# Routed expert feed-forward, windowed head-gated attention, second routed expert feed-forward

A Trainium2 kernel in raw Bass, and a series of changes to it. Each change is traced through the code, then its result is given.

The kernel normalises 32 tiles of 128 tokens, chooses one of eight experts per token, and scatters the rows into expert blocks in `rows_d`, and for the second feed-forward in `late_rows_d`. `ffn(0, ...)` and `ffn(1, ...)` walk those blocks in pairs: the sync engine loads rows, the tensor engine multiplies, the vector and scalar engines apply relu and square. Between the two, a loop over `B` batches computes four dense windowed heads on the tensor engine and twelve short-window heads elementwise, with keys shifted through `k_d`. Each engine runs its own program, and only counting semaphores such as `cleared_s`, `ones_s`, `att_w_s`, `cent_s` and `bias_s` order them. The GpSimd engine clears buffers at the start, then scatters, gathers and shares the elementwise work.

## The inputs

The reference program's inputs, by name, type and shape:

~~~text
L0_attn_x: float32 [8, 512, 128]
L0_attn_Wqk: float32 [128, 256]
L0_attn_bqk: float32 [256]
L0_attn_Wgate: float32 [128, 16]
L0_attn_bgate: float32 [16]
L0_attn_Wproj: float32 [128, 128]
L0_attn_bproj: float32 [128]
L0_ffn_router_w: float32 [8, 128]
L0_ffn_expert_fc: float32 [8, 128, 512]
L0_ffn_expert_proj: float32 [8, 128, 512]
~~~

## The kernel

This version passes the check below. Parts that the changes do not touch are left out, as marked.

~~~python
import concourse.bass as bass
from concourse import mybir
from contextlib import ExitStack
B, T, C = 8, 512, 128
N_TILES = B * T // 128
N_HEADS, HEAD = 16, 8
WINDOWS = [max(4, 128 // 2 ** h) for h in range(N_HEADS)]
DENSE = 4
LIGHT = N_HEADS - DENSE
LC = LIGHT * HEAD
SHIFTS = 4
E, HID = 8, 512
KT = HID // 128
SEG = ((slice(0, 12), slice(12, N_TILES)), (slice(0, 20), slice(20, N_TILES)))
SEG_TILES = [[s.stop - s.start for s in segs] for segs in SEG]
MOST = max(max(n) for n in SEG_TILES)
NBS = [[n + E - 1 for n in ns] for ns in SEG_TILES]
BLOCK0 = [(0, n[0]) for n in NBS]
NB = sum(NBS[0])
SCALE = HEAD ** -0.5
EPS = 1e-5
BIG = 1e30
NP = NB // 2
CROSS = [n[0] // 2 for n in NBS]
HV = HEAD + 1
LQ, DK, LK = 0, LC, LC + DENSE * HV
GL = LK + LC
QKG = GL + N_HEADS
UNITS = 7
RG = 2
GROUPS = N_TILES // RG
LN1 = (slice(0, 6), slice(6, 12), slice(12, 22), slice(22, N_TILES))
LN2 = (slice(0, 12), slice(12, 20), slice(20, N_TILES))
LN_TILES = max(s.stop - s.start for s in (*LN1, *LN2))
OUT_BANK = (2, 6)
ROW = 2 * C + 1
NO_TOKEN = 2.0
PAD = 8
PREV = [min(w, 128) for w in WINDOWS[:DENSE]]
SCORE_AT = []
for h in range(DENSE):
    SCORE_AT.append((h // 2, 0 if h % 2 == 0 else 128 + PREV[h - 1]))
BANK_COLS = [sum(128 + PREV[h] for h in (0, 1)), sum(128 + PREV[h] for h in (2, 3))]
SLOTS = DENSE + 2
SIDE = [0, 128 - PREV[1], 0, PREV[2]]
P_SLOT = (0, 1, 3, 4, 5, 2)
CONST = {"ident": 128, "below": 128, "first_of_ties": E, "block_no": max(max(n) for n in NBS), "full_blocks": MOST,
# ... lines 48 to 52 left out
CONST_COLS = _at
SOON = CONST_AT["mask_first"][0]
def macaron(nc, x_in, w_qkg, b_qkg, w_q4, w_k4, b_q4, b_k4, w_proj, b_proj, w_router, w_fc, w_out, consts, out):
    f32, bf16, i32, u32 = mybir.dt.float32, mybir.dt.bfloat16, mybir.dt.int32, mybir.dt.uint32
    ALU, ACT, AX = mybir.AluOpType, mybir.ActivationFunctionType, mybir.AxisListType
    ds = bass.ds
    ctx = ExitStack()
    with ctx:
        def sb(name, shape, dt=f32):
            return ctx.enter_context(nc.sbuf_tensor(name, shape, dt))
        def sem(name):
            return ctx.enter_context(nc.semaphore(name))
        bank = [ctx.enter_context(nc.psum_tensor(f"bank{i}", [128, 512], f32)) for i in range(8)]
# ... lines 66 to 69 left out
        P = late[:, N_TILES * C:].rearrange("p (u s k) -> p u s k", u=2, k=128)
# ... lines 71 to 91 left out
        def const(name):
            a, b = CONST_AT[name]
            return cst[:, a:b]
# ... lines 95 to 141 left out
        PT = sb("PT", [128, 2, SLOTS, 128])
# ... lines 143 to 153 left out
        rows_d = nc.dram_tensor("rows_d", [NB * 128, C], f32, kind="Internal")
        late_rows_d = nc.dram_tensor("late_rows_d", [NB * 128, ROW], f32, kind="Internal")
        y_d = nc.dram_tensor("y_d", [NB * 128, C], f32, kind="Internal")
        k_d = nc.dram_tensor("k_d", [PAD + B * T, LC], f32, kind="Internal")
# ... lines 158 to 228 left out
        FILL = 8
        EARLY_OUT = 6
        LATE = ((0, 8), (8, NBS[1][0]), (NBS[1][0], NB))
        def placed(f, h):
            return sum(SEG_TILES[g][h] for g in range(f + 1))
        def probs_after(i, n):
            return 16 * i + 4 + 2 * n
        def batch(i):
            return slice(4 * i, 4 * i + 4)
        def len_of(tiles):
            return tiles.stop - tiles.start
        def runs(lo, hi, alone):
            cuts = sorted({lo, hi, *(c for a in alone for c in (a, a + 1) if lo <= c <= hi)})
            return list(zip(cuts, cuts[1:]))
        def ahead(i, n, k):
            i, n = i + (n + k) // UNITS, (n + k) % UNITS
            return (i, n) if i < B else None
        def unit(n):
            if n == 0:
                return 0, [(h, h * 128, 128) for h in range(DENSE)]
            t, k = (n + 1) // 2, (n - 1) % 2
            return t, [(h, SCORE_AT[h][1], 128 + PREV[h]) for h in (2 * k, 2 * k + 1)]
        def slots(n):
            return range(1, DENSE + 1) if n == 0 else range(3) if n % 2 else range(3, SLOTS)
        block = ctx.enter_context(nc.Block())
        def normalise_batch(eng, i):
            eng.wait_ge(rstd_s, len(SEG[0]) + 1 + [4 * i < tiles.stop for tiles in LN2].index(True))
            if i:
                eng.wait_ge(a_px_s, i)
            eng.tensor_tensor(xb[:, :, :], xn[:, ds(i * 4, 4), :],
                              rstd[:, ds(i * 4, 4)].unsqueeze(2).to_broadcast([128, 4, C]), ALU.mult).then_inc(xb_s, 1)
        def light_products(eng, i, u):
            lq = qkg[:, u, :, LQ:LQ + LC]
            eng.wait_ge(ks_s[u], (i // 2 + 1) * 32 * SHIFTS)
            if i:
                eng.wait_ge(lsc_s, i)
            eng.tensor_tensor(prod4[:, :, :, :], ks4[:, u, :, :, :],
                              lq[:, :, 0:HEAD].unsqueeze(1).to_broadcast([128, SHIFTS, 4, HEAD]), ALU.mult)
            eng.tensor_tensor(prod[:, :, :, :], ks[:, u, :, :, :],
                              lq.unsqueeze(1).to_broadcast([128, SHIFTS, 4, LC]), ALU.mult).then_inc(lprod_s, 1)
        def light_parts(eng, i, u):
            eng.wait_ge(lp_s, i + 1)
            eng.tensor_tensor(part4[:, :, :, :].rearrange("p s t d -> p (s t) d"),
                              ks4[:, u, :, :, :].rearrange("p s t d -> p (s t) d"),
                              pl4[:, 0:SHIFTS, :, 0].rearrange("p s t -> p (s t)").unsqueeze(2).to_broadcast(
                                  [128, SHIFTS * 4, HEAD]), ALU.mult)
            eng.tensor_tensor(part[:, :, :, :].rearrange("p s t (h d) -> p (s t h) d", d=HEAD),
                              ks[:, u, :, :, :].rearrange("p s t (h d) -> p (s t h) d", d=HEAD),
                              pl4[:, SHIFTS:, :, :].rearrange("p s t h -> p (s t h)").unsqueeze(2).to_broadcast(
                                  [128, SHIFTS * 4 * LIGHT, HEAD]), ALU.mult).then_inc(lpart_s, 1)
        def normalise(eng, f, r, tiles):
            eng.wait_ge(rstd_s, r)
            eng.wait_ge(rt_px_s, GROUPS * f + tiles.stop // RG)
            eng.tensor_tensor(xn[:, tiles, :], xn[:, tiles, :],
                              rstd[:, tiles].unsqueeze(2).to_broadcast([128, len_of(tiles), C]), ALU.mult).then_inc(norm_s, 1)
        @block.sync
        def _(sp):
            for n, tiles in enumerate(LN1):
                sp.dma_start(x[:, tiles, :], x_v[:, tiles, :]).then_inc(x_in_s[n], 16)
                if n == 0:
                    sp.dma_start(cst[:, 0:SOON], consts[:, 0:SOON]).then_inc(const_s, 16)
                    sp.dma_start(wr[:, :], w_router).then_inc(route_w_s, 16)
            sp.dma_start(cst[:, SOON:], consts[:, SOON:]).then_inc(late_const_s, 16)
            sp.wait_ge(cleared_s, 1)
            for k in range(2):
                sp.dma_start(rows_d[k * NP * 128:(k + 1) * NP * 128, :].rearrange("(p n) c -> p n c", p=128),
                             yg[:, 0:NP, :]).then_inc(zero_s, 16)
            sp.dma_start(k_d[0:PAD, :], yg[0:PAD, 0, 0:LC]).then_inc(zero_s, 16)
            sp.dma_start(fc[:, :, :], w_fc.rearrange("e d h -> d e h")).then_inc(ffn_w_s, 16)
            sp.dma_start(wo[:, :, :, :].rearrange("p e k d -> p (e k) d"),
                         w_out.rearrange("e (k p) d -> p (e k) d", p=128)).then_inc(ffn_w_s, 16)
            for dst, src in ((wqkg, w_qkg), (bqkg, b_qkg.to_broadcast([128, QKG - DENSE]))):
                sp.dma_start(dst[:, 0:DK], src[:, 0:DK]).then_inc(att_w_s, 16)
                sp.dma_start(dst[:, DK:LK].rearrange("p (h d) -> p h d", d=HV)[:, :, 0:HEAD],
                             src[:, LC:LC + DENSE * HEAD].rearrange("p (h d) -> p h d", d=HEAD)).then_inc(att_w_s, 16)
                sp.dma_start(dst[:, LK:QKG], src[:, LC + DENSE * HEAD:QKG - DENSE]).then_inc(att_w_s, 16)
            for dst, src in ((wq4, w_q4), (wk4, w_k4), (bq4, b_q4), (bk4, b_k4), (wproj, w_proj)):
                sp.dma_start(dst[:, :], src).then_inc(att_w_s, 16)
            sp.dma_start(bproj[:, :], b_proj.to_broadcast([128, C])).then_inc(att_w_s, 16)
            def load(f, j):
                src = late_rows_d[ds(j * 256, 256), 0:C] if f else rows_d[ds(j * 256, 256), :]
                sp.dma_start(xs[:, :, :], src.rearrange("(u p) c -> p u c", p=128)).then_inc(ld_s, 16)
            def load_late(f, k):
                if f:
                    a, b = LATE[k]
                    sp.dma_start(xid[:, a:b, :], late_rows_d[a * 128:b * 128, C:].rearrange("(n p) c -> p n c", p=128)
                                 ).then_inc(xid_s[k], 16)
            def store(f, j, v):
                if f:
                    return
                sp.wait_ge(y_s, 2 * j + v + 1)
                sp.dma_start(y_d[ds(j * 256 + v * 128, 128), :], ys[:, v, :]).then_inc(st_s[v], 16)
            def ffn(f):
                def step(j, first=False, last=False):
                    if not first:
                        store(f, j - 1, 1)
                    if not last:
                        sp.wait_ge(px_s, j + (NP * f + 2))
                        load(f, j + 2)
                    store(f, j, 0)
                sp.wait_ge(scat_s[0], 16 * placed(f, 0))
                load(f, 0)
                load_late(f, 0)
                sp.wait_ge(px_s, NP * f + 1)
                load(f, 1)
                load_late(f, 1)
                step(0, first=True)
                with sp.Fori(1, CROSS[f] - 2) as j:
                    step(j)
                sp.wait_ge(scat_s[1], 16 * placed(f, 1))
                load_late(f, 2)
                with sp.Fori(CROSS[f] - 2, NP - 2) as j:
                    step(j)
                step(NP - 2, last=True)
                step(NP - 1, last=True)
                store(f, NP - 1, 1)
            def keys(i, u):
                sp.wait_ge(qkg_s, 2 * i + 2)
                sp.dma_start(k_d[ds(i * T + PAD, T), :].rearrange("(t p) c -> p t c", p=128),
                             qkg[:, u, :, LK:LK + LC]).then_inc(kw_s, 16)
                sp.wait_ge(kw_s, i * 16 + 16)
                for s in range(SHIFTS):
# ... lines 351 to 357 left out
                for h in range(1, DENSE):
                    sp.dma_start(v_side[SIDE[h]:SIDE[h] + PREV[h], u, :, (h - 1) * HV:(h - 1) * HV + HEAD],
                                 qkg[128 - PREV[h]:128, u, 0:3, DK + h * HV:DK + h * HV + HEAD]
                                 ).then_inc(v_side_s[u], 16)
            ffn(0)
            sp.wait_ge(zero_s, 48)
            sp.wait_ge(no_row_s, 1)
            for i in range(B):
                keys(i, i % 2)
                a, b = i * FILL, min((i + 1) * FILL, NB)
                if a < b:
                    sp.dma_start(late_rows_d[a * 128:b * 128, :].rearrange("(p n) c -> p n c", p=128),
                                 no_token.unsqueeze(1).to_broadcast([128, b - a, ROW])).then_inc(no_token_s, 16)
            ffn(1)
            sp.wait_ge(out_s, 16 * NB)
        @block.gpsimd
        def _(pool):
            pool.memset(yg[:, 0:NP, :], 0.0).then_inc(cleared_s, 1)
            pool.memset(ones[:, :], 1.0).then_inc(cleared_s, 1)
            pool.memset(P[:, :, :, :], 0.0).then_inc(cleared_s, 1)
            pool.memset(v_side[:, :, :, :], 0.0).then_inc(cleared_s, 1)
            pool.memset(sc[:, :, :, :], -BIG).then_inc(cleared_s, 1)
            for w, last in ((wqkg, 0.0), (bqkg, 1.0)):
                pool.memset(w[:, DK:LK].rearrange("p (h d) -> p h d", d=HV)[:, :, HEAD:HV], last).then_inc(cleared_s, 1)
            pool.wait_ge(cleared_s, 7)
            for h in range(1, DENSE):
                if h > 1:
                    pool.wait_ge(ones_s, h - 1)
                pool.memset(v_side[SIDE[h]:SIDE[h] + PREV[h], :, :, h * HV - 1:h * HV], 1.0).then_inc(ones_s, 1)
            pool.wait_ge(ones_s, DENSE - 1)
            def scatter(f, h, tiles, steps):
                pool.wait_ge(norm_s, steps)
                pool.wait_ge(slot_s, 2 * f + h + 1)
                for t in range(tiles.start, tiles.stop):
                    pool.indirect_dma_start(
                        out=(late_rows_d if f else rows_d)[:, :],
                        out_offset=bass.IndirectOffsetOnAxis(ap=slot[:, t:t + 1].bitcast(u32), axis=0),
                        in_=rows[:, t, :] if f else xn[:, t, :], in_offset=None).then_inc(scat_s[h], 16)
            def put_out(blocks):
                for b in blocks:
                    pool.wait_ge(y_s, 2 * NP + b + 1)
                    pool.indirect_dma_start(
                        out=out_rows, out_offset=bass.IndirectOffsetOnAxis(ap=xid[:, b, C:C + 1].bitcast(u32), axis=0),
                        in_=xid[:, b, 0:C], in_offset=None, bounds_check=B * T - 1, oob_is_err=False).then_inc(out_s, 16)
            def gather(h):
                for v in range(2):
                    pool.wait_ge(st_s[v], 16 * (CROSS[0] + 1 if h == 0 else NP))
                for t in range(SEG[0][h].start, SEG[0][h].stop):
                    pool.indirect_dma_start(
                        out=yg[:, t, :], out_offset=None, in_=y_d[0:(BLOCK0[0][h] + NBS[0][h]) * 128, :],
                        in_offset=bass.IndirectOffsetOnAxis(ap=slot[:, t:t + 1].bitcast(u32), axis=0)
                    ).then_inc(gath_s[t // 4], 16)
            def squares(n, tiles):
                pool.wait_ge(cent_s, n + 1)
                pool.wait_ge(var_s, n)
                pool.tensor_tensor(sq[:, 0:len_of(tiles), :], xn[:, tiles, :], xn[:, tiles, :], ALU.mult).then_inc(sq_s, 1)
            def centre(tiles):
                pool.wait_ge(mean_s, 1)
                pool.tensor_tensor(xn[:, tiles, :], x[:, tiles, :],
                                   rowsum[:, tiles].unsqueeze(2).to_broadcast([128, len_of(tiles), C]), ALU.add
                                   ).then_inc(cent_s, 1)
            def add_output_bias(n, tiles):
                pool.wait_ge(att_w_s, 16 * 12)
                pool.wait_ge(cent_s, n + 1)
                pool.tensor_tensor(x[:, tiles, :], x[:, tiles, :],
                                   bproj[:, :].unsqueeze(1).to_broadcast([128, len_of(tiles), C]), ALU.add).then_inc(bias_s, 1)
            def window(i):
                if i > 0:
                    light_products(pool, i, i % 2)
                if i + 2 < B:
                    normalise_batch(pool, i + 2)
                if i == 1:
                    centre(LN2[2])
                    squares(6, LN2[2])
                if 3 <= i < 7:
# ... lines 433 to 455 left out
        def _(act):
            act.preload_act_table(ACT.Exp)
            def squares(n, tiles, at=0):
                act.wait_ge(cent_s, n + 1)
                if at == 0 and n:
                    act.wait_ge(var_s, n)
                act.activation(sq[:, at:at + len_of(tiles), :], xn[:, tiles, :], ACT.Square).then_inc(sq_s, 1)
# ... lines 463 to 474 left out
            def copy_rows(f, j, v):
                if v == 0:
                    act.wait_ge(px_s, j + (NP * f + 1))
                act.activation(xT[:, v, :], bank[5][:, v * 128:(v + 1) * 128], ACT.Copy).then_inc(xT_s, 1)
            its_expert = [act.alloc_register(f"expert_of_block{v}") for v in range(2)]
            def load_expert(j, v):
                act.reg_load(its_expert[v], expert[0:1, ds(2 * j + v, 1)])
            def copy_weights(v):
                e = act.snap(its_expert[v], min_val=0, max_val=E - 1)
                act.activation(fcb[:, v, :], fc[:, ds(e, 1), :].rearrange("p e h -> p (e h)"), ACT.Copy)
            def squares_of(f, j, v):
                act.wait_ge(r_s, 2 * j + (2 * NP * f + v + 1))
                block_h = hT[:, v, :, :].rearrange("p k c -> p (k c)")
                act.activation(block_h, block_h, ACT.Square).then_inc(hT_s, 1)
            def ffn_step(f, j, left=2):
                if left == 0:
                    squares_of(f, j, 0)
                    squares_of(f, j, 1)
                    return
                act.wait_ge(h_s, 2 * j + (2 * NP * f + 1))
                copy_weights(0)
# ... lines 496 to 504 left out
            def ffn(f, work, before=()):
                for v in range(2):
                    load_expert(0, v)
                    if f and v:
                        act.wait_ge(proj_s, B)
                    copy_weights(v)
                load_expert(1, 0)
                for w in before:
                    w()
                for v in range(2):
                    copy_rows(f, 0, v)
                for lo, hi in runs(0, NP - 2, work):
                    for w in work.get(lo, ()):
                        w()
                    if hi > lo + 1:
                        with act.Fori(lo, hi) as j:
                            ffn_step(f, j)
                    else:
                        ffn_step(f, lo)
                ffn_step(f, NP - 2, left=1)
                ffn_step(f, NP - 1, left=0)
            def copy_batch(i):
                act.wait_ge(a_px_s, i + 1)
                act.activation(xnT[:, i % 2, :], bank[6][:, :], ACT.Copy).then_inc(a_xT_s, 1)
            def copy_queries(i, heads):
                act.wait_ge(q_s, i + 1)
                for h in heads:
                    act.activation(qT[:, i % 2, h, :], bank[7][:, :], ACT.Identity, bias=bq4s[:, h:h + 1],
                                   scale=const("head_scale")[:, h:h + 1]).then_inc(qkT_s, 1)
            def copy_keys(i):
                act.wait_ge(k_s, i + 1)
                act.activation(kT[:, i % 2, :], bank[6][:, :], ACT.Identity, bias=bk4[:, 0:1]).then_inc(qkT_s, 1)
            def dense_probs(i, n):
                act.wait_ge(nmax_s, UNITS * i + n + 1)
# ... lines 539 to 557 left out
            def light_probs(i):
                act.wait_ge(lsc_s, i + 1)
                act.activation(pl[:, :], scm[:, :], ACT.Exp, scale=SCALE).then_inc(lp_s, 1)
            def gates(i):
                act.wait_ge(gl_s, i + 1)
                act.activation(ge[:, i % 2, :, :], gl[:, :, :], ACT.Exp).then_inc(ge_s, 1)
            def copy_gated(i):
                act.wait_ge(gp_s, i + 1)
                act.activation(gT, bank[6][:, :], ACT.Copy).then_inc(gT_s, 1)
# ... lines 567 to 593 left out
            for g in range(GROUPS):
                for n in (2, 3):
                    if RG * g == LN1[n].start:
                        squares(n, LN1[n])
                route_copy(0, g, (6, 7))
            act.wait_ge(late_const_s, 16)
            act.activation(identb[:, :], ident, ACT.Copy).then_inc(masks_s, 1)
            a, b_ = CONST_AT["mask_first"][0], CONST_AT["mask_rest"][1]
            act.activation(maskb[:, :], cst[:, a:b_], ACT.Copy).then_inc(masks_s, 1)
            act.wait_ge(slot_s, 1)
            act.wait_ge(ffn_w_s, 32)
            ffn(0, {CROSS[0] - 2: [lambda: act.wait_ge(slot_s, 2)]})
            act.wait_ge(att_w_s, 16 * 12)
            act.activation(bq4s[:, :], bq4[:, :], ACT.Copy, scale=SCALE).then_inc(bq_s, 1)
            copy_batch(0)
            act.wait_ge(bq_s, 1)
            copy_queries(0, range(DENSE))
            copy_keys(0)
            gates(0)
            dense_probs(0, 0)
            for i in range(B):
                for n in range(UNITS):
                    slot_of(i, n)
            copy_gated(B - 1)
            route_copy(1, 12, (2, 4))
# ... lines 619 to 624 left out
        def _(dve):
            steps = [0]
            def step(ins):
                steps[0] += 1
                ins.then_inc(step_s, 1)
                dve.wait_ge(step_s, steps[0])
            def row_sums(tiles):
                step(nc.vector.tensor_reduce(rowsum[:, tiles], x[:, tiles, :], AX.X, ALU.add))
            def means(tiles):
                nc.vector.tensor_scalar(rowsum[:, tiles], rowsum[:, tiles], -1.0 / C, None, ALU.mult).then_inc(mean_s, 1)
            def over_c(a, tiles):
                return a[:, tiles].unsqueeze(2).to_broadcast([128, tiles.stop - tiles.start, C])
            def centre(tiles, more=False):
                ins = nc.vector.scalar_tensor_tensor(xn[:, tiles, :], over_c(rowsum, tiles), -1.0 / C,
                                                     x[:, tiles, :], ALU.mult, ALU.add)
                if not more:
                    ins.then_inc(cent_s, 1)
            def sum_squares(n, tiles, at, more=False):
                dve.wait_ge(sq_s, n + 1)
                ins = nc.vector.tensor_reduce(var[:, tiles], sq[:, at:at + len_of(tiles), :], AX.X, ALU.add)
                if not more:
                    ins.then_inc(var_s, 1)
            def variance(n, tiles):
                sum_squares(n, tiles, 0)
            def root_guess(n, tiles):
                dve.wait_ge(var_s, n + 1)
                step(nc.vector.tensor_scalar(var[:, tiles], var[:, tiles], 1.0 / C, EPS, ALU.mult, ALU.add))
                step(nc.vector.tensor_scalar(rstd[:, tiles].bitcast(i32), var[:, tiles].bitcast(i32),
                                             -0.5, float(0x5f3759df), ALU.mult, ALU.add))
            def root_step(tiles, last=False):
                near = newton[:, 0:len_of(tiles)]
                step(nc.vector.tensor_tensor(near, rstd[:, tiles], rstd[:, tiles], ALU.mult))
                step(nc.vector.scalar_tensor_tensor(near, near, -0.5, var[:, tiles], ALU.mult, ALU.mult))
                root = nc.vector.scalar_tensor_tensor(rstd[:, tiles], near, 1.5, rstd[:, tiles], ALU.add, ALU.mult)
                if last:
                    root.then_inc(rstd_s, 1)
                else:
                    step(root)
            def spread(n, tiles):
                root_guess(n, tiles)
                for k in range(3):
                    root_step(tiles, last=k == 2)
            def choose(f, h, b):
                k = SEG_TILES[f][h]
                logits = bank[b][:, 512 - k * E:].rearrange("p (t e) -> p t e", e=E)
                def along(ap):
                    return ap.unsqueeze(2).to_broadcast([128, k, E])
                dve.wait_ge(logit_s, GROUPS * f + SEG[f][h].stop // RG)
                step(nc.vector.tensor_reduce(top[:, 0:k], logits, AX.X, ALU.max))
                step(nc.vector.tensor_tensor(tied[:, 0:k, :], logits, along(top[:, 0:k]), ALU.is_equal))
                step(nc.vector.tensor_tensor(tied[:, 0:k, :], tied[:, 0:k, :],
                                             const("first_of_ties").unsqueeze(1).to_broadcast([128, k, E]), ALU.mult))
                step(nc.vector.tensor_reduce(top2[:, 0:k], tied[:, 0:k, :], AX.X, ALU.max))
                nc.vector.tensor_tensor(hot[:, 0:k, :], tied[:, 0:k, :], along(top2[:, 0:k]),
                                        ALU.is_equal).then_inc(hot_s, 1)
            def by_expert(a, k):
                return a[:, 0:E * k].rearrange("p (e t) -> p e t", e=E)
            def count_blocks(f, h, b):
                k = SEG_TILES[f][h]
# ... lines 684 to 688 left out
                step(nc.vector.tensor_tensor(n_tok[:, :], by_expert(upto, k)[:, :, k - 1], by_expert(before, k)[:, :, 0],
                                             ALU.subtract))
                step(nc.vector.tensor_tensor(by_expert(over, k), n_tok[:, :].unsqueeze(2).to_broadcast([128, E, k]),
                                             const("full_blocks")[:, 0:k].unsqueeze(1).to_broadcast([128, E, k]), ALU.is_gt))
                step(nc.vector.tensor_reduce(n_blk[:, :], by_expert(over, k), AX.X, ALU.add))
# ... lines 694 to 715 left out
            def relu(f, j, v):
                dve.wait_ge(h_s, 2 * j + (2 * NP * f + v + 1))
                nc.vector.tensor_scalar(hT[:, v, :, :].rearrange("p k c -> p (k c)"), bank[v][:, :], 0.0, None,
                                        ALU.max).then_inc(r_s, 1)
# ... lines 720 to 737 left out
            def ffn(f, work):
                for lo, hi in runs(0, NP, {0, 1, *work}):
                    if hi > lo + 1:
                        with dve.Fori(lo, hi) as j:
                            ffn_step(f, j)
                    else:
                        between, after = work.get(lo, ((), ()))
                        ffn_step(f, lo, lo == 0, lo == 1, between)
                        for w in after:
                            w()
                copy_out(f, NP - 1, 1)
# ... lines 749 to 754 left out
            def add_bias(i, k):
                dve.wait_ge(qkg_p_s, 2 * i + k + 1)
                nc.vector.tensor_tensor(qkg[:, i % 2, 2 * k:2 * k + 2, :],
                                        bank[5][:, 0:2 * QKG].rearrange("p (t c) -> p t c", t=2),
                                        bqkg[:, :].unsqueeze(1).to_broadcast([128, 2, QKG]), ALU.add).then_inc(qkg_s, 1)
            def dense_max(i, n):
                dve.wait_ge(s_s, UNITS * i + n + 1)
# ... lines 762 to 785 left out
            def gate_logits(i):
# ... lines 787 to 790 left out
                step(nc.vector.tensor_reduce(gmax[:, :], g, AX.X, ALU.max))
                nc.vector.tensor_tensor(gl[:, :, :], g, gmax[:, :].unsqueeze(2).to_broadcast([128, 4, N_HEADS]),
                                        ALU.subtract).then_inc(gl_s, 1)
            def over_d(a):
                return a.unsqueeze(a.ndim).to_broadcast(list(a.shape) + [HEAD])
            def light_outputs(i):
                dve.wait_ge(lpart_s, i + 1)
# ... lines 798 to 803 left out
            def gate(i):
                u = i % 2
                dve.wait_ge(ge_s, i + 1)
                step(nc.vector.tensor_reduce(gsum[:, :], ge[:, u, :, :], AX.X, ALU.add))
                nc.vector.tensor_tensor(dg[:, :, DENSE:], den[:, :, :], gsum[:, :].unsqueeze(2).to_broadcast([128, 4, LIGHT]), ALU.mult)
                dve.wait_ge(pv_s, 4 * i + 4)
                dense = bank[4][:, 0:4 * DENSE * HV].rearrange("p (t h d) -> p t h d", t=4, d=HV)
                step(nc.vector.tensor_tensor(dg[:, :, 0:DENSE], dense[:, :, :, HEAD],
                                             gsum[:, :].unsqueeze(2).to_broadcast([128, 4, DENSE]), ALU.mult))
                step(nc.vector.reciprocal(rc[:, :, :], dg[:, :, :]))
                step(nc.vector.tensor_tensor(fac[:, :, :], ge[:, u, :, :], rc[:, :, :], ALU.mult))
# ... lines 815 to 822 left out
            def attended(i):
                dve.wait_ge(proj_s, i + 1)
                dve.wait_ge(bias_s, 1 if i < LN2[0].stop // 4 else 2)
                nc.vector.tensor_tensor(x[:, ds(i * 4, 4), :], bank[7][:, :].rearrange("p (t c) -> p t c", t=4),
                                        x[:, ds(i * 4, 4), :], ALU.add).then_inc(att_s, 1)
            def half_attended(i):
                dve.wait_ge(att_s, i)
# ... lines 830 to 863 left out
                    if n == 5:
                        gate_logits(i + 1)
                if n == 4 - early:
                    light_scores(i)
                if i >= 2:
                    if n == (4 if i == 2 else 2) and i + 1 < B:
                        variance(7 + i - 2, batch(i - 2))
                    if n == (6 if i == 2 else 5) and i < 6:
                        spread(7 + i - 2, batch(i - 2))
                if (i, n) in besides:
                    besides[i, n]()
            dve.wait_ge(const_s, 16)
            dve.wait_ge(cleared_s, 7)
            dve.wait_ge(x_in_s[0], 16)
            row_sums(LN1[0])
            centre(LN1[0])
            dve.wait_ge(x_in_s[1], 16)
            row_sums(LN1[1])
            centre(LN1[1])
            dve.wait_ge(x_in_s[2], 16)
            row_sums(LN1[2])
            centre(LN1[2])
            sum_squares(0, LN1[0], 0)
            sum_squares(1, LN1[1], LN1[0].stop)
            spread(1, SEG[0][0])
# ... lines 889 to 904 left out
            def add_early(i):
                return lambda: residual(batch(i), i + 1)
            def sum_early(i):
                return lambda: row_sums(batch(i))
            def centre_early(i):
                return lambda: centre(batch(i), more=i < 2)
            def squares_early(i):
                return lambda: sum_squares(4, batch(i), 4 * i, more=i < 2)
            def root_early(last=False):
                return lambda: root_step(LN2[0], last)
            ffn(0, {NP - 8: ([add_early(0)], [add_early(1)]),
                    NP - 7: ([add_early(2)], [sum_early(0)]),
                    NP - 6: ([sum_early(1)], [sum_early(2)]),
                    NP - 5: ([centre_early(0)], [centre_early(1)]),
                    NP - 4: ([centre_early(2)], ()),
                    NP - 3: ((), [squares_early(0)]),
                    NP - 2: ([squares_early(1)], [squares_early(2)]),
                    NP - 1: ([lambda: root_guess(4, LN2[0]), root_early()], [root_early(), root_early(last=True)])})
            nc.vector.memset(no_token, NO_TOKEN).then_inc(no_row_s, 1)
            nc.vector.tensor_copy(token.bitcast(i32), const("token"))
            dve.wait_ge(att_w_s, 16 * 12)
            dve.wait_ge(late_const_s, 16)
            add_bias(0, 0)
            normalise_batch(nc.vector, 1)
            add_bias(0, 1)
            gate_logits(0)
            dense_max(0, 0)
            dense_max(0, 1)
            for i in range(B):
                for n in range(UNITS):
                    slot_of(i, n)
            last = SEG[1][1]
            spread(11, batch(4))
            normalise(nc.vector, 1, len(SEG[0]) + len(LN2) + 5, batch(4))
# ... lines 939 to 946 left out
            def late_loaded(k):
                return lambda: dve.wait_ge(xid_s[k], 16)
            def root_late(last_step=False):
                return lambda: root_step(last, last_step)
            choose(1, 1, 2)
            ffn(1, {0: ([late_loaded(0)], ()),
                    1: ((), [lambda: root_guess(14, last), root_late()]),
                    2: ([root_late()], [root_late(True)]),
                    3: ([lambda: count_blocks(1, 1, 2)], [lambda: place_blocks(1, 1)]),
# ... lines 956 to 958 left out
        def _(pe):
            def route_turn(f, g, banks):
                m = GROUPS * f + g
                if f == 0:
                    pe.wait_ge(cent_s, 1 + [RG * g < tiles.stop for tiles in LN1].index(True))
                else:
                    pe.wait_ge(cent_s, len(LN1) + len(LN2) + 1 + RG * g // 4)
                if f == 1 and RG * g == SEG[1][1].start:
                    pe.wait_ge(slot_s, 3)
                if m > 1:
                    pe.wait_ge(rt_T_s, m - (banks[0] != banks[1]))
                for k in range(RG):
                    mm = pe.transpose(bank[banks[g % 2]][:, k * 128:(k + 1) * 128], xn[:, RG * g + k, :], ident)
                mm.then_inc(rt_px_s, 1)
# ... lines 973 to 981 left out
            def rank(f, h, b):
                pe.wait_ge(hot_s, 2 * f + h + 1)
                cols = SEG_TILES[f][h] * E
                choice = hot[:, 0:SEG_TILES[f][h], :].rearrange("p t e -> p (t e)")
                pe.matmul(bank[b][:, 0:cols], const("below"), choice, start=True, stop=True)
                pe.matmul(bank[b][:, cols:2 * cols], ones[:, 0:128], choice, start=True, stop=True).then_inc(rank_s, 1)
            def turn_rows(f, j):
                pe.wait_ge(ld_s, (j + (NP * f + 1)) * 16)
                for v in range(2):
                    mm = pe.transpose(bank[5][:, v * 128:(v + 1) * 128], xs[:, v, :], ident)
                mm.then_inc(px_s, 1)
# ... lines 993 to 999 left out
            def second_products(f, j, v):
# ... lines 1001 to 1005 left out
                mm.then_inc(py_s, 1)
            def ffn_step(f, j, first=False, last=False):
                first_products(f, j, 0)
                if first:
# ... lines 1010 to 1016 left out
            def ffn(f, work):
                pe.wait_ge(ffn_w_s, 32)
                turn_rows(f, 0)
                ffn_step(f, 0, first=True)
                for lo, hi in runs(1, NP - 1, work):
                    for w in work.get(lo, ()):
                        w()
                    if hi > lo + 1:
                        with pe.Fori(lo, hi) as j:
                            ffn_step(f, j)
                    else:
                        ffn_step(f, lo)
                for w in work.get(NP - 1, ()):
                    w()
                ffn_step(f, NP - 1, last=True)
                second_products(f, NP - 1, 1)
            def turn_batch(i):
                pe.wait_ge(xb_s, i + 1)
                if i >= 3:
                    pe.wait_ge(gT_s, i - 2)
                for t in range(4):
                    mm = pe.transpose(bank[6][:, t * 128:(t + 1) * 128], xb[:, t, :], ident)
                mm.then_inc(a_px_s, 1)
            def dense_queries(i):
                pe.wait_ge(a_xT_s, i + 1)
                if i >= 3:
                    pe.wait_ge(att_s, i - 2)
                pe.matmul(bank[7][:, :], wq4[:, :], xnT[:, i % 2, :], start=True, stop=True).then_inc(q_s, 1)
            def dense_keys(i):
                pe.matmul(bank[6][:, :], wk4[:, :], xnT[:, i % 2, :], start=True, stop=True).then_inc(k_s, 1)
            def project_tiles(i, k):
                if 2 * i + k:
# ... lines 1049 to 1076 left out
            def outputs(i, t):
# ... lines 1078 to 1082 left out
                u = i % 2
                v = lambda tile, h: qkg[:, u, tile, DK + h * HV:DK + (h + 1) * HV]
                o = lambda h, to: bank[4][:, (t * DENSE + h) * HV:(t * DENSE + to) * HV]
                if t:
                    pe.matmul(o(0, 1), PT[:, t % 2, 0, :], v(t - 1, 0), start=True, stop=False)
# ... lines 1088 to 1100 left out
            def project(i):
                pe.wait_ge(gT_s, i + 1)
                for t in range(4):
                    mm = pe.matmul(bank[7][:, t * 128:(t + 1) * 128], gT[:, t * 128:(t + 1) * 128], wproj[:, :],
                                   start=True, stop=True)
                mm.then_inc(proj_s, 1)
# ... lines 1107 to 1130 left out
                        turn_gated(i - 1)
                    if n == 5:
                        project(i - 1)
                if i >= 2:
                    g, at = 2 * (i - 2), 5 if i + 1 == B else 1
                    if n in (at + 1, at + 2):
                        route_logits(1, g + n - at - 1, 2)
                    if n in (at, at + 1):
                        route_turn(1, g + n - at, (2, 2))
                if (i, n) == (6, 5):
                    rank(1, 0, 2)
            pe.wait_ge(const_s, 16)
            pe.wait_ge(cleared_s, 7)
            pe.wait_ge(route_w_s, 16)
            route_turn(0, 0, (6, 7))
            for g in range(GROUPS):
                if g + 1 < GROUPS:
                    route_turn(0, g + 1, (6, 7))
                route_logits(0, g, 4 if RG * g < SEG[0][0].stop else 3)
                if g == 8:
                    rank(0, 0, 4)
            rank(0, 1, 3)
            ffn(0, {})
            pe.wait_ge(att_w_s, 16 * 12)
            pe.wait_ge(masks_s, 2)
            pe.wait_ge(ones_s, DENSE - 1)
            turn_batch(0)
            dense_queries(0)
            dense_keys(0)
            for k in range(2):
                project_tiles(0, k)
            scores(0, 0)
            scores(0, 1)
            pe.wait_ge(y_s, 2 * NP)
            for i in range(B):
                for n in range(UNITS):
                    slot_of(i, n)
            route_logits(1, 11, 2)
# ... lines 1169 to 1171 left out
            def last_added():
                pe.wait_ge(att_s, B)
# ... lines 1174 to 1178 left out
            last_added()
            ffn(1, {1: [lambda: rank(1, 1, 2)]})
def kernel(**inputs):
    import numpy as np
    import concourse.bacc as bacc
    from concourse import mybir as mb
    from concourse.bass_utils import run_bass_kernel_spmd as run
    a = {k.split("_", 1)[1]: np.ascontiguousarray(v) for k, v in inputs.items()}
    wqk, bqk = a["attn_Wqk"], a["attn_bqk"]
    def spread_heads(w):
        z = np.zeros((w.shape[0], 32 - HEAD), w.dtype)
        return np.concatenate([p for h in range(DENSE) for p in (w[:, h * HEAD:(h + 1) * HEAD], z)], axis=1)
    p = np.arange(128)
    key = np.arange(-128, 128)
    lag = p[:, None] - key[None, :]
    off = [np.where((lag >= 0) & (lag < w), 0.0, -BIG) for w in WINDOWS[:DENSE]]
    o = np.arange(7, -1, -1)
    light = np.where(p[:, None, None] < o[None, :, None], -BIG, np.zeros((128, 8, LIGHT)))
    consts = {
        "ident": np.eye(128), "below": np.triu(np.ones((128, 128)), 1),
        "mask_first": np.concatenate([m[:, 128:] for m in off], axis=1),
        "mask_rest": np.concatenate([m[:, 128 - v:] for m, v in zip(off, PREV)], axis=1),
        "light_mask": light.reshape(128, -1),
        "first_of_ties": np.tile(np.arange(E, 0, -1), (128, 1)),
        "block_no": np.tile(np.arange(max(max(n) for n in NBS)), (128, 1)),
        "full_blocks": np.tile(128 * np.arange(MOST), (128, 1)),
        "token": p[:, None] + 128 * np.arange(N_TILES)[None, :],
        "head_scale": SCALE * (p[:, None] // 32 == np.arange(DENSE)[None, :]),
    }
    consts = np.concatenate([consts[n] for n in CONST], axis=1).astype(np.float32)
    no_bias = np.zeros(HEAD, bqk.dtype)
    b_q4 = np.concatenate([spread_heads(np.concatenate([bqk[h * HEAD:(h + 1) * HEAD] if g == h else no_bias
                                                        for g in range(DENSE)])[None, :]).reshape(128, 1)
                           for h in range(DENSE)], axis=1)
    arrays = {
        "x": a["attn_x"],
        "w_qkg": np.concatenate([wqk[:, DENSE * HEAD:], a["attn_Wgate"]], axis=1),
        "b_qkg": np.concatenate([bqk[DENSE * HEAD:], a["attn_bgate"]])[None, :],
        "w_q4": spread_heads(wqk[:, :C]), "w_k4": spread_heads(wqk[:, C:]),
        "b_q4": b_q4, "b_k4": spread_heads(bqk[None, C:]).reshape(128, 1),
        "w_proj": a["attn_Wproj"], "b_proj": a["attn_bproj"][None, :],
        "w_router": a["ffn_router_w"].T, "w_fc": a["ffn_expert_fc"],
        "w_out": a["ffn_expert_proj"].transpose(0, 2, 1), "consts": consts,
    }
    arrays = {k: np.ascontiguousarray(v) for k, v in arrays.items()}
    nc = bacc.Bacc("TRN2", target_bir_lowering=False, num_devices=1)
    args = [nc.dram_tensor(f"in_{n}", v.shape, mb.dt.from_np(v.dtype), kind="ExternalInput").ap() for n, v in arrays.items()]
    out = nc.dram_tensor("out_rows", (B, T, C), mb.dt.float32, kind="ExternalOutput").ap()
    macaron(nc, *args, out)
    r = run(nc, [{f"in_{n}": v for n, v in arrays.items()}], core_ids=[0])
    return r.results[0]["out_rows"]
~~~

## The check

Each version is built for the chip and then run in the instruction-level simulator with its race detector on. The run must end, and the outputs must be finite and agree with the reference within bounds. A version can fail by a data race (a PSUM bank conflict among them), a semaphore race, a deadlock, NaN or inf, wrong values, a read of memory that it has not written, or a refusal by the build. The simulator fills memory that was never written with NaN and refuses most reads of bytes that still belong to an earlier tile.

## Change 1, to the kernel above

~~~diff
--- before.py
+++ after.py
@@ -377,14 +377,14 @@
             pool.memset(P[:, :, :, :], 0.0).then_inc(cleared_s, 1)
             pool.memset(v_side[:, :, :, :], 0.0).then_inc(cleared_s, 1)
             pool.memset(sc[:, :, :, :], -BIG).then_inc(cleared_s, 1)
-            for w, last in ((wqkg, 0.0), (bqkg, 1.0)):
-                pool.memset(w[:, DK:LK].rearrange("p (h d) -> p h d", d=HV)[:, :, HEAD:HV], last).then_inc(cleared_s, 1)
-            pool.wait_ge(cleared_s, 7)
+            pool.wait_ge(cleared_s, 5)
             for h in range(1, DENSE):
                 if h > 1:
                     pool.wait_ge(ones_s, h - 1)
                 pool.memset(v_side[SIDE[h]:SIDE[h] + PREV[h], :, :, h * HV - 1:h * HV], 1.0).then_inc(ones_s, 1)
-            pool.wait_ge(ones_s, DENSE - 1)
+            for w, last in ((wqkg, 0.0), (bqkg, 1.0)):
+                pool.memset(w[:, DK:LK].rearrange("p (h d) -> p h d", d=HV)[:, :, HEAD:HV], last).then_inc(ones_s, 1)
+            pool.wait_ge(ones_s, DENSE + 1)
             def scatter(f, h, tiles, steps):
                 pool.wait_ge(norm_s, steps)
                 pool.wait_ge(slot_s, 2 * f + h + 1)
@@ -873,7 +873,7 @@
                 if (i, n) in besides:
                     besides[i, n]()
             dve.wait_ge(const_s, 16)
-            dve.wait_ge(cleared_s, 7)
+            dve.wait_ge(cleared_s, 5)
             dve.wait_ge(x_in_s[0], 16)
             row_sums(LN1[0])
             centre(LN1[0])
@@ -1140,7 +1140,7 @@
                 if (i, n) == (6, 5):
                     rank(1, 0, 2)
             pe.wait_ge(const_s, 16)
-            pe.wait_ge(cleared_s, 7)
+            pe.wait_ge(cleared_s, 5)
             pe.wait_ge(route_w_s, 16)
             route_turn(0, 0, (6, 7))
             for g in range(GROUPS):
@@ -1153,7 +1153,7 @@
             ffn(0, {})
             pe.wait_ge(att_w_s, 16 * 12)
             pe.wait_ge(masks_s, 2)
-            pe.wait_ge(ones_s, DENSE - 1)
+            pe.wait_ge(ones_s, DENSE + 1)
             turn_batch(0)
             dense_queries(0)
             dense_keys(0)
~~~

The memsets of the extra columns of `wqkg` and `bqkg` move after the `v_side` ones and count on `ones_s`, with the waits on `cleared_s` and `ones_s` adjusted. Two things are to be checked: whether `add_bias` on the vector engine is ordered after the `bqkg` memset, and whether the increments of `cleared_s` and `ones_s` add up to what each waiter now asks for.

`add_bias` opens with `dve.wait_ge(qkg_p_s, 2 * i + k + 1)` and reads `bank[5]`. The tensor engine calls `project_tiles(0, k)` behind `pe.wait_ge(ones_s, DENSE + 1)`, which covers the `bqkg` memset. `cleared_s` gets five increments (`yg`, `ones`, `P`, `v_side`, `sc`) against waits for 5. `ones_s` gets 3 + 2 = 5 against `DENSE + 1` = 5. Both places hold.

What breaks lies inside the GpSimd queue. The `v_side` memset for h = 3 covers `SIDE[3]:SIDE[3] + PREV[3]`, partitions 32 to 47, and the 128-partition `wqkg` memset follows with no wait.

The Trainium skill's "GPSIMD Engine Reference" says a Q7 core starts the next instruction once its own share is done, whatever the others are doing. Shares count from an instruction's first partition: core 0 writes 32 to 47 in the first memset, core 2 in the second. Core 2 has no share in the first, so it can write there while core 0 still does. Two cores writing the same 16 partitions can corrupt data: a race.

Verdict: it fails with a data race.

Result: the version failed with a data race.

~~~text
RaceCondition: Serialization hazard (Pool instruction with Q7 core 0 writing SBUF partitions 32-47 then Pool instruction with Q7 core 2 writing SBUF partitions 32-47): the earlier instruction is Pool instruction #12 and engine Pool is only synchronized with Pool instructions through #11 when the current instruction issues; two Q7 cores both reading, or both writing, the same 16 SBUF partitions at the same time can corrupt data and hang the Pool engine (seen on trn2 hardware). Make the Pool engine wait for the earlier instruction's completion before it issues the current one.
Earlier instruction:
I-367 :  PL Memset wait:S[side_ones_set]>=2 out=[dt.float32@v_side_set+5210:[[162, 16], [27, 6]]] mode=Const constant=1065353216  update:S[side_ones_set]++1
Current instruction:
[cut]
~~~

## Change 2, to the kernel above

~~~diff
--- before.py
+++ after.py
@@ -297,13 +297,9 @@
             sp.dma_start(fc[:, :, :], w_fc.rearrange("e d h -> d e h")).then_inc(ffn_w_s, 16)
             sp.dma_start(wo[:, :, :, :].rearrange("p e k d -> p (e k) d"),
                          w_out.rearrange("e (k p) d -> p (e k) d", p=128)).then_inc(ffn_w_s, 16)
-            for dst, src in ((wqkg, w_qkg), (bqkg, b_qkg.to_broadcast([128, QKG - DENSE]))):
-                sp.dma_start(dst[:, 0:DK], src[:, 0:DK]).then_inc(att_w_s, 16)
-                sp.dma_start(dst[:, DK:LK].rearrange("p (h d) -> p h d", d=HV)[:, :, 0:HEAD],
-                             src[:, LC:LC + DENSE * HEAD].rearrange("p (h d) -> p h d", d=HEAD)).then_inc(att_w_s, 16)
-                sp.dma_start(dst[:, LK:QKG], src[:, LC + DENSE * HEAD:QKG - DENSE]).then_inc(att_w_s, 16)
-            for dst, src in ((wq4, w_q4), (wk4, w_k4), (bq4, b_q4), (bk4, b_k4), (wproj, w_proj)):
+            for dst, src in ((wqkg, w_qkg), (wq4, w_q4), (wk4, w_k4), (bq4, b_q4), (bk4, b_k4), (wproj, w_proj)):
                 sp.dma_start(dst[:, :], src).then_inc(att_w_s, 16)
+            sp.dma_start(bqkg[:, :], b_qkg.to_broadcast([128, QKG])).then_inc(att_w_s, 16)
             sp.dma_start(bproj[:, :], b_proj.to_broadcast([128, C])).then_inc(att_w_s, 16)
             def load(f, j):
                 src = late_rows_d[ds(j * 256, 256), 0:C] if f else rows_d[ds(j * 256, 256), :]
@@ -377,9 +373,7 @@
             pool.memset(P[:, :, :, :], 0.0).then_inc(cleared_s, 1)
             pool.memset(v_side[:, :, :, :], 0.0).then_inc(cleared_s, 1)
             pool.memset(sc[:, :, :, :], -BIG).then_inc(cleared_s, 1)
-            for w, last in ((wqkg, 0.0), (bqkg, 1.0)):
-                pool.memset(w[:, DK:LK].rearrange("p (h d) -> p h d", d=HV)[:, :, HEAD:HV], last).then_inc(cleared_s, 1)
-            pool.wait_ge(cleared_s, 7)
+            pool.wait_ge(cleared_s, 5)
             for h in range(1, DENSE):
                 if h > 1:
                     pool.wait_ge(ones_s, h - 1)
@@ -417,7 +411,7 @@
                                    rowsum[:, tiles].unsqueeze(2).to_broadcast([128, len_of(tiles), C]), ALU.add
                                    ).then_inc(cent_s, 1)
             def add_output_bias(n, tiles):
-                pool.wait_ge(att_w_s, 16 * 12)
+                pool.wait_ge(att_w_s, 16 * 8)
                 pool.wait_ge(cent_s, n + 1)
                 pool.tensor_tensor(x[:, tiles, :], x[:, tiles, :],
                                    bproj[:, :].unsqueeze(1).to_broadcast([128, len_of(tiles), C]), ALU.add).then_inc(bias_s, 1)
@@ -603,7 +597,7 @@
             act.wait_ge(slot_s, 1)
             act.wait_ge(ffn_w_s, 32)
             ffn(0, {CROSS[0] - 2: [lambda: act.wait_ge(slot_s, 2)]})
-            act.wait_ge(att_w_s, 16 * 12)
+            act.wait_ge(att_w_s, 16 * 8)
             act.activation(bq4s[:, :], bq4[:, :], ACT.Copy, scale=SCALE).then_inc(bq_s, 1)
             copy_batch(0)
             act.wait_ge(bq_s, 1)
@@ -873,7 +867,7 @@
                 if (i, n) in besides:
                     besides[i, n]()
             dve.wait_ge(const_s, 16)
-            dve.wait_ge(cleared_s, 7)
+            dve.wait_ge(cleared_s, 5)
             dve.wait_ge(x_in_s[0], 16)
             row_sums(LN1[0])
             centre(LN1[0])
@@ -922,7 +916,7 @@
                     NP - 1: ([lambda: root_guess(4, LN2[0]), root_early()], [root_early(), root_early(last=True)])})
             nc.vector.memset(no_token, NO_TOKEN).then_inc(no_row_s, 1)
             nc.vector.tensor_copy(token.bitcast(i32), const("token"))
-            dve.wait_ge(att_w_s, 16 * 12)
+            dve.wait_ge(att_w_s, 16 * 8)
             dve.wait_ge(late_const_s, 16)
             add_bias(0, 0)
             normalise_batch(nc.vector, 1)
@@ -1140,7 +1134,7 @@
                 if (i, n) == (6, 5):
                     rank(1, 0, 2)
             pe.wait_ge(const_s, 16)
-            pe.wait_ge(cleared_s, 7)
+            pe.wait_ge(cleared_s, 5)
             pe.wait_ge(route_w_s, 16)
             route_turn(0, 0, (6, 7))
             for g in range(GROUPS):
@@ -1151,7 +1145,7 @@
                     rank(0, 0, 4)
             rank(0, 1, 3)
             ffn(0, {})
-            pe.wait_ge(att_w_s, 16 * 12)
+            pe.wait_ge(att_w_s, 16 * 8)
             pe.wait_ge(masks_s, 2)
             pe.wait_ge(ones_s, DENSE - 1)
             turn_batch(0)
@@ -1188,6 +1182,9 @@
     def spread_heads(w):
         z = np.zeros((w.shape[0], 32 - HEAD), w.dtype)
         return np.concatenate([p for h in range(DENSE) for p in (w[:, h * HEAD:(h + 1) * HEAD], z)], axis=1)
+    def with_ones(w, last):
+        column = np.full((w.shape[0], 1), last, w.dtype)
+        return np.concatenate([p for h in range(DENSE) for p in (w[:, h * HEAD:(h + 1) * HEAD], column)], axis=1)
     p = np.arange(128)
     key = np.arange(-128, 128)
     lag = p[:, None] - key[None, :]
@@ -1212,8 +1209,10 @@
                            for h in range(DENSE)], axis=1)
     arrays = {
         "x": a["attn_x"],
-        "w_qkg": np.concatenate([wqk[:, DENSE * HEAD:], a["attn_Wgate"]], axis=1),
-        "b_qkg": np.concatenate([bqk[DENSE * HEAD:], a["attn_bgate"]])[None, :],
+        "w_qkg": np.concatenate([wqk[:, DENSE * HEAD:C], with_ones(wqk[:, C:C + DENSE * HEAD], 0.0), wqk[:, C + DENSE * HEAD:],
+                                 a["attn_Wgate"]], axis=1),
+        "b_qkg": np.concatenate([bqk[None, DENSE * HEAD:C], with_ones(bqk[None, C:C + DENSE * HEAD], 1.0),
+                                 bqk[None, C + DENSE * HEAD:], a["attn_bgate"][None, :]], axis=1),
         "w_q4": spread_heads(wqk[:, :C]), "w_k4": spread_heads(wqk[:, C:]),
         "b_q4": b_q4, "b_k4": spread_heads(bqk[None, C:]).reshape(128, 1),
         "w_proj": a["attn_Wproj"], "b_proj": a["attn_bproj"][None, :],
~~~

The host now packs the extra columns into `w_qkg` and `b_qkg`, so each loads in one DMA, the two memsets go, and waits on `att_w_s` and `cleared_s` drop. Two things are to be checked: whether the packed columns fall where `DK`, `LK` and `GL` place them, and whether `16 * 8` on `att_w_s` stands for every weight load having landed.

The constants give `DK` = 96, `LK` = 96 + 36 = 132, `GL` = 228 and `QKG` = 244. The host's `w_qkg` joins `wqk[:, 32:128]` (96 columns), `with_ones` of the next 32 columns (4 heads of 8 + 1, so 36), the last 96 key columns and 16 gate columns. The pieces start at 0, 96, 132 and 228, and each head's extra column is its ninth, as `HV` = 9 expects. `b_qkg` is packed alike, with 1.0 in the extra columns and width 244 for `to_broadcast([128, QKG])`.

`att_w_s` is raised by six loads in the loop, then `bqkg` and `bproj`: 8 × 16 = 128, the value that the GpSimd, scalar, vector and tensor waits ask for. Since 128 is the whole sum, reaching it takes every load's full count.

`cleared_s` now has five memsets, and its three waits for the full count ask for 5. No memset touches `wqkg` or `bqkg`, so each load is the sole writer, and every reader stands behind `att_w_s`.

Verdict: it passes the check.

Result: the version passed the check.

## Change 3, on top of change 2

~~~diff
--- before.py
+++ after.py
@@ -867,7 +867,7 @@
                 if (i, n) in besides:
                     besides[i, n]()
             dve.wait_ge(const_s, 16)
-            dve.wait_ge(cleared_s, 5)
+            dve.wait_ge(cleared_s, 7)
             dve.wait_ge(x_in_s[0], 16)
             row_sums(LN1[0])
             centre(LN1[0])
~~~

The vector engine's opening wait on `cleared_s` goes from 5 to 7, and nothing else changes. Two things are to be checked: whether everything the vector engine touches after that wait is ordered after the memset that fills it, and whether the increments of `cleared_s` in the program add up to at least the value awaited.

Right after the wait the vector engine runs `row_sums(LN1[0])` and `centre(LN1[0])`, which touch `x`, `rowsum` and `xn`; none of these is filled by a memset. The buffers that are (`yg`, `ones`, `P`, `v_side`, `sc`) were all covered at 5. The extra columns of `bqkg` arrive by DMA under `att_w_s`. The order is sound.

In the version it starts from, those five memsets are the only ones carrying `.then_inc(cleared_s, 1)`. The count stops at 5, and `dve.wait_ge(cleared_s, 7)` asks for two more.

The other engines then run dry. The tensor engine passes its own wait for 5 and stops in `route_turn(0, 0, (6, 7))` at `cent_s` >= 1, which the vector engine's `centre` would raise. The GpSimd engine's `scatter` needs `norm_s`, which follows `rstd_s` from the vector engine's `root_step`. The sync engine waits for `scat_s[0]` at 16 × 12. None of them has a further increment of `cleared_s` to come, so the program never ends.

Verdict: it deadlocks.

Result: the version deadlocked.

~~~text
DeadlockException: Deadlock detected!
simulate(): machine quiescent with 25 timeline(s) still parked — deadlock:
  The program has branches, so an instruction said to be still to come may never run.
  Core 0: DVE is stuck at I-
~~~

## Change 4, to the kernel above

~~~diff
--- before.py
+++ after.py
@@ -873,7 +873,7 @@
                 if (i, n) in besides:
                     besides[i, n]()
             dve.wait_ge(const_s, 16)
-            dve.wait_ge(cleared_s, 7)
+            dve.wait_ge(cleared_s, 5)
             dve.wait_ge(x_in_s[0], 16)
             row_sums(LN1[0])
             centre(LN1[0])
@@ -1140,7 +1140,7 @@
                 if (i, n) == (6, 5):
                     rank(1, 0, 2)
             pe.wait_ge(const_s, 16)
-            pe.wait_ge(cleared_s, 7)
+            pe.wait_ge(cleared_s, 5)
             pe.wait_ge(route_w_s, 16)
             route_turn(0, 0, (6, 7))
             for g in range(GROUPS):
~~~

The vector and tensor engines' opening waits on `cleared_s` drop from 7 to 5, while the GpSimd engine still counts seven memsets and waits for 7. Two things are to be checked: whether the memsets of `wqkg` and `bqkg` are ordered before `project_tiles` and `add_bias` by another path, and whether the work right after the lowered waits needs only the first five memsets.

The GpSimd engine runs `pool.wait_ge(cleared_s, 7)` before its three `v_side` memsets of 1.0, and those alone raise `ones_s`. The tensor engine waits `pe.wait_ge(ones_s, DENSE - 1)`, that is 3, before `turn_batch(0)` and the `project_tiles(0, k)` calls. So `wqkg` and `bqkg` are filled before any projection. `add_bias` waits on `qkg_p_s` before it reads `bank[5]`, which the projections fill, so it inherits that order. The weight loads write columns `0:HEAD` of each head and the memsets `HEAD:HV`, so those two never overlap.

After the lowered waits the vector engine runs `row_sums` and `centre` on `x` and `xn`, and the tensor engine transposes `xn` with `ident`. `rank` reads `ones`, the second memset. The Trainium skill's "TensorE: Matmul & The Clock Gate" gives each Q7 core a strict FIFO, and these memsets span every partition, so a count of 5 means `yg`, `ones`, `P`, `v_side` and `sc`. With seven increments available, no wait can starve.

Verdict: it passes the check.

Result: the version passed the check.
